# A change to a kernel

A Trainium2 kernel in raw Bass. Each change is traced through the code before it is run; then its result is given, and at the end why.

## The inputs

From the reference program:

~~~python
kernel_name = 'mk_conv_seq_d2_conv_nhwc256_r2_77eefb'
~~~

The reference program's inputs, by name, type and shape:

~~~text
x: float32 [2, 128, 128, 128]
L0_conv_n1_g: float32 [128]
L0_conv_n1_b: float32 [128]
L0_conv_n2_g: float32 [128]
L0_conv_n2_b: float32 [128]
L0_conv_w1: float32 [2, 8, 16, 16]
L0_conv_b1: float32 [2, 8, 16]
L0_conv_w2: float32 [2, 8, 16, 16]
L0_conv_b2: float32 [2, 8, 16]
L0_conv_mw1: float32 [128, 512]
L0_conv_mb1: float32 [512]
L0_conv_mw2: float32 [512, 128]
L0_conv_mb2: float32 [128]
L1_conv_n1_g: float32 [128]
L1_conv_n1_b: float32 [128]
L1_conv_n2_g: float32 [128]
L1_conv_n2_b: float32 [128]
L1_conv_w1: float32 [2, 8, 16, 16]
L1_conv_b1: float32 [2, 8, 16]
L1_conv_w2: float32 [2, 8, 16, 16]
L1_conv_b2: float32 [2, 8, 16]
L1_conv_mw1: float32 [128, 512]
L1_conv_mb1: float32 [512]
L1_conv_mw2: float32 [512, 128]
L1_conv_mb2: float32 [128]
~~~

## The kernel

This version passes the check below. Parts that the changes do not touch are left out, as marked.

~~~python
from contextlib import ExitStack
import numpy as np
import concourse.bass as bass
from concourse import mybir
F32 = mybir.dt.float32
F32R = mybir.dt.float32r
I32 = mybir.dt.int32
ALU = mybir.AluOpType
ACT = mybir.ActivationFunctionType
P = 128
IMAGES, LAYERS = 2, 2
H = W = C = 128
HALF = C // 2
BLOCK = 16
QUART = HALF // 2
# ... lines 16 to 18 left out
KWS = W // 2
ROWS = 4
TILES = H // ROWS
TOK = ROWS * W
GROUP = 4
CGROUPS = C // GROUP
BATCHES = KWS // GROUP
UNITS = 2 * BATCHES + 2
LN_EPS = 1e-5
LAM = 0.01
DC = float(np.sqrt(H * W))
THIRD = float(np.sqrt(3 / 8))
# ... lines 31 to 35 left out
Z_POOL = TILES - 2
BATCH = (2, 4, 4, 5, 5, 5, 4, 3)
PRO_POOL = (0, 2, 2, 2, 2, 3, 1, 1)
# ... lines 39 to 46 stand in the diff
SOON = 24
V_DVE = SOON // 2 + 2
V_ACT = CGROUPS - V_DVE
# ... lines 50 to 57 left out
HELD = TILES - 1
HELD_BANK = (6, 7, 0, 2)
def row_of():
    h = np.arange(P)
    h[:HALF], h[HALF] = np.arange(1, HALF + 1), 0
    return h
def dft_constants():
    n = np.arange(P, dtype=np.float64)
    h = row_of().astype(np.float64)
    turn = 2 * np.pi / P
    scale = 1 / np.sqrt(P)
    k = np.arange(EVEN, dtype=np.float64)
    cos = np.cos(turn * np.outer(n, k)) * scale
# ... lines 71 to 78 stand in the diff
    do = 2 * np.stack([-sin, -cos], 2)[:, :KWS]
    for d in (de, do):
        d[:, 0, 0], d[:, 0, 1] = cos[:, 0], cos[:, KWS]
# ... lines 82 to 88 stand in the diff
    def __init__(self, eng, sem):
        self.eng, self.sem, self.base, self.trip, self.n = eng, sem, 0, None, 0
    def add(self, ins):
        ins.then_inc(self.sem, 1)
        self.n += 1
# ... lines 94 to 101 left out
def afno(nc, x, consts, params, out):
    ctx = ExitStack()
    with ctx:
        top = [(nc.sbuf_base + 63) // 64 * 64]
        def at(name, shape, offset, dtype=F32):
            return nc.alloc_sbuf_tensor_at(name, shape, dtype, offset=offset)
        def size(shape):
            return int(np.prod(shape[1:])) * 4
        def sb(name, shape, dtype=F32):
            offset = top[0]
            top[0] = (offset + size(shape) + 31) // 32 * 32
# ... lines 113 to 115 left out
        work_at = top[0]
        first = sb("first", [P, H, C])
        work_end = top[0]
        arena_at = [0, 0]
        arena = [None, None]
        for i in range(2):
            arena_at[i] = top[0]
# ... lines 123 to 134 stand in the diff
            return paired[(s + 1) % 2]
        def resid_of(s):
# ... lines 137 to 143 stand in the diff
        wraw = sb("wraw", [P, 2, 2, 2, BLOCK])
        vectors = sb("vectors", [P, 4, 2])
        b1v, dcbias = vectors[:, 2, :], vectors[:, 3, :]
        gain64, beta64 = ((vectors[:, i, 0:1], swapped[:, i, 1:2]) for i in range(2))
        b2rep = sb("b2rep", [P, 2, 2, HALF])
        b2cols = sb("b2cols", [P, 2, HALF, 2])
        betarow = sb("betarow", [P, C])
        gain1 = sb("gain1", [P, C])
# ... lines 152 to 155 left out
        rstd = sb("rstd", [P, 2, 4 * ROWS])
        var = sb("var", [P, 4 * ROWS])
        nt0 = sb("nt0", [P, 4 * ROWS])
        xout_at = top[0]
# ... lines 160 to 171 left out
        xnext = at("xnext", [P, 4, ROWS, C], o); o += size(xnext.shape)
        gz = at("gz", [P, 4, ROWS, C], o); o += size(gz.shape)
        hn = at("hn", [P, 2, ROWS, C], o); o += size(hn.shape)
# ... lines 175 to 182 left out
        xlast = at("xlast", [P, 2, ROWS, C], o); o += size(xlast.shape)
# ... lines 184 to 191 left out
        ps = ctx.enter_context(nc.psum_tensor("ps", [P, 8, 512], F32))
# ... lines 193 to 199 left out
        st_pro, z_dve, z_act, z_pool, gz_done, r_done, r_dve = (
            sem(n) for n in ("st_pro", "z_dve", "z_act", "z_pool", "gz_done", "r_done", "r_dve"))
        s1_mm, a_act, a_dve = (sem(n) for n in ("s1_mm", "a_act", "a_dve"))
        s2_mm, m1_mm, m2_mm = sem("s2_mm"), sem("m1_mm"), sem("m2_mm")
        g_out, o_out, v_out, y_done = (sem(n) for n in ("g_out", "o_out", "v_out", "y_done"))
# ... lines 205 to 207 left out
        iw_mm, h2_done, rs_done = sem("iw_mm"), sem("h2_done"), sem("rs_done")
        iw_soon = sem("iw_soon")
        hn_done, t_mm, hi_out, lo_out = sem("hn_done"), sem("t_mm"), sem("hi_out"), sem("lo_out")
# ... lines 211 to 221 left out
        def tile_of(j, r):
            t = 2 * j + r // 2
            return t * -1 + (TILES - 1) if r % 2 else t
# ... lines 225 to 235 left out
        def inverse_std(dve, chain, m2, v, y, t):
# ... lines 237 to 252 left out
            chain.add(dve.scalar_tensor_tensor(y, t, 1.5, y, ALU.add, ALU.mult))
            chain.settle()
        def spectrum_of(n):
            return n if isinstance(n, int) and n < 2 else n - 2
        def place(c):
            return c % HALF, c // HALF
        def evict_a(copy, s, q, g, cg, r):
            dst = spec_of(s)[:, :, q, g ^ q, :, bass.ds(GROUP * cg, GROUP)]
            return copy(dst, ps[:, 2 + r].rearrange("p (i k r) -> p k r i", i=GROUP, r=2))
        def pairs(row):
            return row.rearrange("p (t e) -> p t e", e=2)
        def zrow(s, h):
            return rows_of(s)[:, :, bass.ds(h, 1), :].rearrange("p t h e -> p t (h e)")
        RESID_IN = (16 * 4, 16 * 4, 16 * (TILES - 8))
        def by_row(tile):
# ... lines 268 to 273 stand in the diff
            n = GROUP // 2
            return copy(v_of(s)[:, bass.ds(n * cg, n), :, :], ps[:, r].rearrange("p (t e h) -> p t h e", t=n, e=2))
        def load_weights(eng, p):
            for g in range(2):
                for r in range(2):
                    own_rows = slice(HALF * g + QUART * r, HALF * g + QUART * (r + 1))
                    turn = slice(None, None, -1 if r else 1)
                    for w, q0, q1, h in ((1, 0, 2, g), (0, 0, 1, g), (0, 1, 2, 1 - g)):
                        given_rows = slice(QUART * h, QUART * (h + 1))
                        eng.dma_start(wraw[own_rows, w, :, q0:q1], p["blocks"][given_rows, w, turn, q0:q1]).then_inc(
                            spec_in, 16)
            b2 = p["b2"].unsqueeze(0).to_broadcast([P, 2, 2, HALF])
            eng.dma_start(b2rep[:, :, :, :], b2).then_inc(spec_in, 16)
        @block.sync
        def _(sp):
            def load_vectors(layer):
                p = params[layer]
                halves = p["vectors"].rearrange("(r g i) v q -> g r i v q", r=2, g=2)
                for g in range(2):
                    own_rows = slice(HALF * g, HALF * (g + 1))
                    sp.dma_start(vectors[own_rows, 0:3, :], halves[g]).then_inc(vec_in, 16)
                    sp.dma_start(swapped[own_rows, :, :], halves[1 - g]).then_inc(vec_in, 16)
                sp.dma_start(betarow[0:1, :], p["n1_b"]).then_inc(vec_in, 16)
            def load_gain(layer):
                sp.dma_start(gain1[:, :], params[layer]["n1_g"].to_broadcast([P, C])).then_inc(gain_in, 16)
# ... lines 299 to 308 left out
            for b in range(len(BATCH)):
                lo, hi = at_row[b], at_row[b + 1]
                if lo <= HALF < hi:
                    load_first(b, lo, HALF - lo, lo + 1)
                    sp.dma_start(first[:, HALF, :], source[0][0]).then_inc(row0_in, 16)
# ... lines 314 to 316 left out
            sp.dma_start(cst[:, :CONSTS - MASKS], consts[:, :CONSTS - MASKS]).then_inc(cst_in, 16)
# ... lines 318 to 329 left out
            def put_aside(s, j, r):
                sp.wait_ge(r_done, R_POOL0 + TILES * s + 4 * j + r + 1)
                to = aside[(s + 1) % 2, bass.ds(4 * j + r, 1)].rearrange("t w h c -> w (t h) c")
                sp.dma_start(to, gz[:, r]).then_inc(gz_st[r], 16)
            for s, (layer, _) in enumerate(STEPS):
# ... lines 335 to 365 left out
                for n in range(TILES):
                    sp.wait_ge(ih_mm, CGROUPS * s + n + 1)
# ... lines 368 to 398 left out
        def _(pe):
            def dc_bias(n):
# ... lines 401 to 404 left out
                for q in range(2):
                    if q:
                        pe.wait_ge(dc_mm, 2 * n + 1)
                    for g in range(2):
                        rows_, cols = slice(HALF * g, HALF * g + QUART), slice(HALF * (g ^ q), HALF * (g ^ q) + HALF)
                        mm = pe.matmul(ps[cols, 7, q:q + 1], w1s[rows_, 0, q].rearrange("p r c -> p (r c)"),
                                       beta64[q][rows_], start=(q == 0), stop=True, skip_group_check=True)
                    mm.then_inc(dc_mm, 1)
# ... lines 413 to 422 stand in the diff
                    pe.wait_ge(z_dve, Z_DVE0 + 2 * s)
                else:
                    pe.wait_ge(st_pro, len(BATCH) - 1)
                    for _ in range(12):
                        pe.matmul(ps[:, 2, 0:P], IDENT, FH, start=True, stop=True)
                    pe.wait_ge(z_dve, Z_DVE0)
# ... lines 429 to 443 stand in the diff
                    pe.wait_ge(g_out, 2 * BATCHES * s + g - 1)
                for i in range(GROUP):
                    mm = pe.matmul(ps[:, q, P * i:P * i + P],
                                   spec_of(s)[:, GROUP * b + i, q].rearrange("p g r c -> p (g r c)"), FH,
                                   start=True, stop=True)
                mm.then_inc(s2_mm, 1)
            def mix1(s, p):
                alone = p == 1
                if not alone:
                    pe.wait_ge(g_out, 2 * BATCHES * s + spectrum_of(2 * p + 1) + 1)
                if p:
                    pe.wait_ge(o_out, UNITS * s + 2 * p)
                def quarters(j0, j1, depth, src, dst, kind, start=False):
                    for q in range(2):
                        for g in range(2):
                            own_rows = slice(HALF * g + depth[0], HALF * g + depth[1])
                            cols = slice(HALF * (g ^ q), HALF * (g ^ q) + HALF)
                            to = ps[cols, 2 + q].rearrange("p (j k) -> p j k", j=GROUP)[:, j0:j1]
                            mm = pe.matmul(to[:, :, dst[0]:dst[1]], w1s[own_rows, kind, q].rearrange("p r c -> p (r c)"),
                                           gsb[own_rows, q, j0:j1, src[0]:src[1]], start=start, stop=True,
                                           skip_group_check=True)
# ... lines 465 to 472 stand in the diff
                elif p:
                    mm = sums(0, GROUP, (0, HALF), 0, 1, 2, True)
                else:
                    sums(1, GROUP, (0, HALF), 0, 1, 2, True)
                    sums(0, 1, (0, QUART), 0, 1, 2)
                    for q in range(2):
                        mm = pe.matmul(ps[:, 2 + q, 0:1], IDENT, dcbias[:, q:q + 1], start=False, stop=True,
                                       skip_group_check=True)
                mm.then_inc(m1_mm, 2)
            def mix2(s, p):
                kws = 1 if p == 1 else GROUP
# ... lines 484 to 487 left out
                for q in range(2):
                    pe.wait_ge(o_out, UNITS * s + 2 * p + q + 1)
                    for i in range(kws):
                        at_ = GROUP * HALF * q + HALF * i
                        for c in range(2):
                            for g in range(2):
                                own_rows, k = slice(HALF * g, HALF * (g + 1)), slice(HALF * c, HALF * (c + 1))
                                mm = pe.matmul(ps[k, 4 + 2 * (p % 2) + g, at_:at_ + HALF], osb[own_rows, q, i, k],
                                               w2s[own_rows, q].rearrange("p r c -> p (r c)"), start=True, stop=True)
                mm.then_inc(m2_mm, 2)
            def filter_(s):
                for cg in (CGROUPS // 2 - 2, CGROUPS // 2 - 1):
                    evicted(s, cg)
                pe.wait_ge(x_out, X_CREDIT + TILES * s - (s > 0))
                dft_h(s, 0)
                for cg in (CGROUPS - 2, CGROUPS - 1):
                    evicted(s, cg)
# ... lines 505 to 512 stand in the diff
                    if p == EDGE_PAIR + 1:
                        pe.wait_ge(y_done, (UNITS + 1) * s + 2 * EDGE_PAIR + 2)
                    mix2(s, p)
# ... lines 516 to 523 stand in the diff
                else:
                    pe.wait_ge(v_out, UNITS * s + UNITS - 2)
                    keep_warm(8, 6)
            def edges(s):
                pe.wait_ge(t_edge, s + 1)
                pe.wait_ge(v_out, UNITS * s + 2 * EDGE_PAIR)
                for i, m in enumerate((REVERSE, IDENT)):
                    mm = pe.matmul(ps[:, 6, 0:2 * C], m, tedge[:, i].rearrange("p k c -> p (k c)"),
                                   start=(i == 0), stop=(i == 1))
                mm.then_inc(x_mm, 1)
            def turned(s, cg):
                if cg > SOON + 3:
                    pe.wait_ge(v_act, V_ACT * s + cg // 2 + 1 + (cg - SOON - 3) // 2)
                elif cg % 2:
# ... lines 538 to 540 left out
            def first_pair(s, a, b):
                if a == 0:
                    pe.wait_ge(h2_done, TILES * s)
                    if s:
                        pe.wait_ge(gelu_out, CHUNKS * (TILES * s - 1) + 2)
                for cg in (b - 2, b - 1):
                    turned(s, cg)
                t = slice(GROUP // 2 * a, GROUP // 2 * b)
                for bank, m, h0 in ((6, DE, 0), (7, DO, H - ROWS)):
                    dst = ps[:, bank - (2 if a else 0), 0:ROWS * GROUP * (b - a)]
                    mm = pe.matmul(dst, m, v_of(s)[:, t, h0:h0 + ROWS, :], start=True, stop=True)
                mm.then_inc(iw_soon if a == 0 else iw_mm, 1)
            def idft_h(s):
                pe.wait_ge(y_done, (UNITS + 1) * (s + 1) - 1)
                for cg in range(CGROUPS):
                    if cg == CGROUPS // 2:
# ... lines 557 to 559 left out
                    for i in range(GROUP):
                        ch, q = place(GROUP * cg + i)
                        mm = pe.matmul(ps[:, cg % 4, P * i:P * i + P],
                                       y_of(s)[:, q, ch, :], IH, start=True, stop=True)
                    mm.then_inc(ih_mm, 1)
                    if cg == SOON + 1:
                        first_pair(s, 0, SOON)
            def mlp_bias(s):
                pe.wait_ge(raw_in, RAW_IN * (s // IMAGES + 1))
                for m in range(CHUNKS):
                    mm = pe.matmul(ps[:, 3, m:m + 1], mw1raw[:, P * m:P * m + P], beta2[:, 0:1],
                                   start=(m == 0), stop=(m == CHUNKS - 1), skip_group_check=True)
                mm.then_inc(mlp_b_mm, 1)
            def idft_w(s, p):
                pe.wait_ge(h2_done, TILES * s + 2 * p)
                even = v_of(s)[:, :, bass.ds(p * ROWS, ROWS), :]
                odd = v_of(s)[:, :, bass.ds(p * -ROWS + (H - ROWS), ROWS), :]
                pe.matmul(ps[:, 6], DE, even, start=True, stop=True)
                if isinstance(p, int) and p == PAIRS - 1:
                    dst = ps[:, 7].rearrange("p (t h e) -> p t h e", h=ROWS, e=2)
                    pe.matmul(dst[:, :, 1:], DO, odd[:, :, 1:], start=True, stop=True, skip_group_check=True)
                    mm = pe.matmul(dst[:, :, 0], DE, odd[:, :, 0], start=False, stop=True, skip_group_check=True)
                else:
                    mm = pe.matmul(ps[:, 7], DO, odd, start=True, stop=True)
                mm.then_inc(iw_mm, 1)
            def turn(s, n, r):
                pe.wait_ge(hn_done, TILES * s + n + 1)
                if not (isinstance(n, int) and n < 2):
                    pe.wait_ge(lo_out, TILES * s + n - 1)
                for i in range(ROWS):
                    mm = pe.transpose(ps[:, 4 + r % 2, P * i:P * i + P], hn[:, r % 2, i, :], IDENT)
                mm.then_inc(t_mm, 1)
            def products(layer, r, m, bank):
                h, l = mw1h[:, layer, P * m:P * m + P], mw1l[:, layer, P * m:P * m + P]
                pe.matmul(bank, h, hth[:, r % 2, :], start=True, stop=False)
                pe.matmul(bank, h, htl[:, r % 2, :], start=False, stop=False)
                pe.matmul(bank, l, hth[:, r % 2, :], start=False, stop=True).then_inc(f1_mm, 1)
            def fc1_held(s, m):
                if m == 0:
                    pe.wait_ge(lo_out, TILES * s)
                    pe.wait_ge(v_out, UNITS * s + UNITS - 2)
                products((s - 1) // IMAGES, HELD, m, ps[:, HELD_BANK[m]])
            def fc2_held(s):
                for m in range(CHUNKS):
                    pe.wait_ge(gelu_out, CHUNKS * (TILES * s - 1) + m + 1)
                    for i in range(ROWS):
                        mm = pe.matmul(ps[:, HELD % 2, P * i:P * i + P], gel[:, HELD % 2, m, P * i:P * i + P],
                                       mw2[:, (s - 1) // IMAGES, m, :], start=(m == 0 and i == 0), stop=(m == CHUNKS - 1),
                                       skip_group_check=True)
                mm.then_inc(f2_mm, 1)
            def fc1(s, n, r, m):
                if m == 0:
                    pe.wait_ge(lo_out, TILES * s + n + 1)
# ... lines 613 to 615 left out
            def fc2(s, n, r, m):
# ... lines 617 to 622 left out
                if m == CHUNKS - 1:
                    mm.then_inc(f2_mm, 1)
# ... lines 625 to 627 left out
            def mlp(s):
# ... lines 629 to 652 left out
                def tile(j, r):
                    n = 4 * j + r
                    known = n if isinstance(j, int) else 4
                    for m in range(CHUNKS):
                        if known + 1 < end:
                            fc1(s, n + 1, r + 1, m)
                        fc2(s, n, r, m)
                        if m == 0 and r % 2 == 0 and known + 4 < TILES:
                            idft_w(s, 2 * j + r // 2 + 2)
                        if m == 1 and known + 2 < TILES:
                            turn(s, n + 2, r + 2)
                with pe.Fori(0, TILES // 4 - 2) as j:
# ... lines 665 to 675 left out
                mlp(s)
        @block.scalar
        def _(act):
# ... lines 679 to 684 stand in the diff
                    act.wait_ge(m1_mm, UNITS * s + n - 1)
                act.copy(gsb[:, q].rearrange("p j k -> p (j k)"), ps[:, q]).then_inc(g_out, 1)
            def o_relu(s, n, q, kws=GROUP):
# ... lines 688 to 690 left out
                dst = osb[:, q, 0:kws, :].rearrange("p j k -> p (j k)")
                act.activation(dst, ps[:, 2 + q, 0:P * kws], ACT.Relu, bias=b1v[:, q:q + 1]).then_inc(o_out, 1)
            def v_out_(s, cg, r):
                act.wait_ge(ih_mm, CGROUPS * s + cg + 1)
                evict_v(act.copy, s, cg, r).then_inc(v_act, 1)
            def normal(s, j, r, part):
# ... lines 697 to 701 left out
                for i in (2 * part, 2 * part + 1):
                    row = resid_of(s)[:, bass.ds(ROWS * n + i, 1), :].rearrange("p h c -> p (h c)")
                    ins = act.activation(hn[:, r % 2, i, :], row, ACT.Identity,
                                         bias=shift[:, r // 2, r % 2 * ROWS + i:r % 2 * ROWS + i + 1],
                                         scale=rstd[:, r // 2, r % 2 * ROWS + i:r % 2 * ROWS + i + 1])
                if part:
                    ins.then_inc(hn_done, 1)
            def hi(s, n, r):
                act.wait_ge(t_mm, TILES * s + n + 1)
                act.copy(hth[:, r % 2, :], ps[:, 4 + r % 2]).then_inc(hi_out, 1)
# ... lines 712 to 723 left out
            act.dma_start(cst[:, CONSTS - MASKS:], consts[:, CONSTS - MASKS:]).then_inc(mask_in, 16)
            load_weights(act, params[0])
            for b in range(len(BATCH)):
                act.wait_ge(st_pro, b + 1)
                for t in range(sum(BATCH[:b + 1]) - PRO_ACT[b], sum(BATCH[:b + 1])):
                    for i in range(ROWS):
                        h = t * ROWS + i
                        ins = act.activation(zrow(0, h), pairs(first[:, h, :]), ACT.Identity,
                                             bias=pnm[:, h:h + 1], scale=prs[:, h:h + 1])
                    ins.then_inc(z_act, 1)
            for s in range(len(STEPS)):
# ... lines 735 to 745 stand in the diff
                else:
                    act.wait_ge(early_st, 16 * EARLY)
                for q in range(2):
# ... lines 749 to 788 left out
                def tile(j, r):
                    n = 4 * j + r
                    known = n if isinstance(j, int) else 4
                    for m in range(CHUNKS):
                        if m == 2 and known + 2 < TILES:
                            hi(s, n + 2, (r + 2) % 4)
                        if known + 1 < end:
                            gelu(s, n + 1, (r + 1) % 4, m)
                        if m == 0 and known + 2 < TILES:
                            normal(s, j + (r + 2) // 4, (r + 2) % 4, 1)
                        if m == 3 and known + 3 < TILES:
                            normal(s, j + (r + 3) // 4, (r + 3) % 4, 0)
# ... lines 801 to 809 left out
        def _(dve):
# ... lines 811 to 827 left out
            def chain_step(b, k):
# ... lines 829 to 836 left out
                elif k == CHAIN - 1:
                    ins = dve.scalar_tensor_tensor(pnm[:, own_rows], pst[:, own_rows, 1], -1.0, y, ALU.mult, ALU.mult)
                    ins.then_inc(st_pro, 1)
# ... lines 840 to 851 left out
            for b in range(len(BATCH)):
# ... lines 853 to 856 left out
                for i in range(2 * BATCH[b]):
                    h = ROWS * t0 + 2 * i
                    src = first[:, h:h + 2, :].rearrange("p h c -> p c h")
                    ins = dve.bn_stats(pst[:, h:h + 2, :].rearrange("p h k -> p (h k)"), src)
                    if i == 2 * BATCH[b] - 1:
                        own.add(ins)
# ... lines 863 to 869 left out
            for b in range(len(BATCH)):
                t0 = sum(BATCH[:b])
                for t in range(t0 + PRO_POOL[b], t0 + BATCH[b] - PRO_ACT[b]):
                    for i in range(ROWS):
                        h = ROWS * t + i
                        ins = dve.tensor_scalar(zrow(0, h), pairs(first[:, h, :]), pst[:, h, 1:2], prs[:, h:h + 1],
# ... lines 876 to 884 stand in the diff
                    own.add(dve.tensor_copy(ps[:, 7, C:2 * C], gain1[:, :]))
                    dve.wait_ge(z_dve, Z_DVE0)
                    dve.wait_ge(z_act, sum(PRO_ACT))
# ... lines 888 to 891 left out
                h = slice(ROWS * t, ROWS * t + ROWS)
                tmp = ps[:, 6].rearrange("p (h c) -> p h c", h=ROWS)
                own.add(dve.tensor_tensor(by_row(tmp), ztile(0, ROWS * t), gains(ps[:, 7, C:2 * C]), ALU.mult))
                own.settle()
                dve.tensor_tensor(first[:, h, :], first[:, h, :], tmp, ALU.add).then_inc(r_dve, 1)
            def shrink(s, n, b, q, odd, kws=GROUP):
                dve.wait_ge(m2_mm, UNITS * s + n + 1)
                v, cl = vsb[:, q, :, 0:kws], csb[:, q, :, 0:kws]
                bias = b2cols[:, q].rearrange("p (g i) r -> p g i r", g=2).unsqueeze(3).to_broadcast([P, 2, QUART, kws, 2])
# ... lines 901 to 907 left out
                if kws == 1 or isinstance(b, int) and b == 0:
                    edge = yedge[:, 0 if kws > 1 else 1, :, :, q].rearrange("p r c -> p c r")
                    ins = dve.tensor_tensor(edge, v[:, :, 0], cl[:, :, 0], ALU.subtract)
                    if kws == 1:
                        ins.then_inc(y_done, 1)
# ... lines 913 to 918 left out
                dve.tensor_tensor(dst, v, cl, ALU.subtract).then_inc(y_done, 1)
            def edges(s):
# ... lines 921 to 928 left out
                ins.then_inc(t_edge, 1)
            def edges_out(s):
# ... lines 931 to 933 left out
                for r in range(2):
                    ins = dve.tensor_scalar(dst[:, r], src[:, r], 0.5, None, ALU.mult)
                ins.then_inc(y_done, 1)
            def v_out_(s, cg, r):
                dve.wait_ge(ih_mm, CGROUPS * s + cg + 1)
                evict_v(dve.tensor_copy, s, cg, r).then_inc(v_dve, 1)
            def split_weights(s):
                dve.wait_ge(raw_in, RAW_IN * (s // IMAGES + 1))
                h, l = mw1h[:, s // IMAGES, :], mw1l[:, s // IMAGES, :]
                own.add(dve.tensor_scalar(h, mw1raw[:, :], gain2[:, 0:1], None, ALU.mult))
                own.settle()
                dve.scalar_tensor_tensor(l, mw1raw[:, :], gain2[:, 0:1], h.bitcast(F32),
                                         ALU.mult, ALU.subtract).then_inc(mlp_w, 1)
# ... lines 947 to 949 left out
            def first_sums(s, a, b):
                t = slice(GROUP // 2 * a, GROUP // 2 * b)
                top, low = (by_row(resid_of(s)[:, ROWS * e:ROWS * e + ROWS, :])[:, :, t] for e in range(2))
                even, odd = (ps[:, bank - (2 if a else 0), 0:ROWS * GROUP * (b - a)].rearrange(
                    "p (t h e) -> p h t e", h=ROWS, e=2) for bank in (6, 7))
                return top, low, even, odd
            def h2_evens(s, a, b):
                top, low, even, _ = first_sums(s, a, b)
                own.add(dve.tensor_tensor(top, even, top, ALU.add))
                own.add(dve.tensor_tensor(low, even[:, ::-1], low, ALU.add))
            def h2_odds(s, a, b):
                top, low, _, odd = first_sums(s, a, b)
                own.add(dve.tensor_tensor(top, odd[:, ::-1], top, ALU.add))
                own.add(dve.tensor_tensor(low, low, odd, ALU.subtract))
            def h2(s, i, h):
                dve.wait_ge(iw_mm, PAIRS * s + 2 * i + h + 1)
                last = isinstance(i, int) and 2 * i + h == PAIRS - 1
                top, low = (by_row(resid_of(s)[:, bass.ds(ROWS * (4 * i + 2 * h + e), ROWS), :]) for e in range(2))
                even = ps[:, 6].rearrange("p (t h e) -> p h t e", h=ROWS, e=2)
                odd = ps[:, 7].rearrange("p (t h e) -> p h t e", h=ROWS, e=2)
                own.add(dve.tensor_tensor(top, even, top, ALU.add))
                if last:
                    dve.tensor_tensor(low[:, 0:1], odd[:, 0:1], low[:, 0:1], ALU.add)
                    own.add(dve.tensor_tensor(low[:, 1:], even[:, 2::-1], low[:, 1:], ALU.add))
                    own.settle()
                    dve.tensor_tensor(top[:, 0:3], odd[:, :0:-1], top[:, 0:3], ALU.add)
                    ins = dve.tensor_tensor(low[:, 1:], low[:, 1:], odd[:, 1:], ALU.subtract)
                else:
                    own.add(dve.tensor_tensor(low, even[:, ::-1], low, ALU.add))
                    own.settle()
                    dve.tensor_tensor(top, odd[:, ::-1], top, ALU.add)
                    ins = dve.tensor_tensor(low, low, odd, ALU.subtract)
                ins.then_inc(h2_done, 2)
            def lower(s, n, r):
                dve.wait_ge(hi_out, TILES * s + n + 1)
                dve.tensor_tensor(htl[:, r % 2, :], ps[:, 4 + r % 2], hth[:, r % 2, :].bitcast(F32),
                                  ALU.subtract).then_inc(lo_out, 1)
            def x_new(s, i, r):
# ... lines 988 to 995 left out
                t = resid_of(s)[:, bass.ds(ROWS * n, ROWS), :].rearrange("p h c -> p (h c)")
# ... lines 997 to 1010 left out
            for s in range(len(STEPS)):
# ... lines 1012 to 1015 left out
                if s == 0:
                    for t in range(R_DVE):
                        residual(t)
# ... lines 1019 to 1028 stand in the diff
                    shrink(s, q, 0, q, 0)
                for q in range(2):
                    shrink(s, 2 + q, BATCHES, q, 1, kws=1)
                edges(s)
                def batch(b, odd):
                    for q in range(2):
                        shrink(s, 2 * b + 2 + q, b, q, odd)
# ... lines 1036 to 1039 left out
                with dve.Fori(EDGE_PAIR // 2, BATCHES // 2 - 1) as i:
# ... lines 1041 to 1043 left out
                own.leave(BATCHES // 2 - 1)
# ... lines 1045 to 1060 left out
                def pair(i, h):
# ... lines 1062 to 1081 left out
                    if main:
                        dve.wait_ge(h2_done, TILES * s + 2 * q + 2)
                        for e in range(2):
                            ins = bn(resid_of(s), (4 * i + 2 * h + e) * ROWS, stats[:, h, e * ROWS:(e + 1) * ROWS, :])
                    if nxt and known >= 4:
                        dve.wait_ge(z_new, Z_POOL * s + 2 * q - 6)
                    if nxt:
                        for e in range(2):
                            dve.wait_ge(xn_in[2 * h + e], 16 * ((TILES // 4 - h) * s + i))
                            rows_ = slice((2 + e) * ROWS, (3 + e) * ROWS)
                            ins = bn(xnext[:, 2 * h + e], 0, stats[:, h, rows_, :])
                    if nxt and known == PAIRS:
# ... lines 1094 to 1096 left out
                        for e in range(2):
                            ins = bn(xlast[:, e], 0, stats[:, h, e * ROWS:(e + 1) * ROWS, :])
                    if known == 1:
                        lower(s, 1, 1)
                    if main or nxt:
                        own.add(ins)
                        own.settle()
                        a, b = 0, 4 * ROWS if nxt else 2 * ROWS
                        inverse_std(dve, own, stats[:, h, a:b, 2], var[:, a:b], rstd[:, h, a:b], nt0[:, a:b])
                        dve.scalar_tensor_tensor(shift[:, h, a:b], stats[:, h, a:b, 1], -1.0, rstd[:, h, a:b],
                                                 ALU.mult, ALU.mult).then_inc(rs_done, 1)
                    if nxt and known == PAIRS:
# ... lines 1109 to 1118 stand in the diff
                    if 1 < known <= PAIRS:
                        lower(s, 2 * q - 1, (2 * h - 1) % 4)
                    if known > PAIRS and not last:
# ... lines 1122 to 1144 left out
        def _(pool):
            own = Chain(pool, pool_own)
            def build_spectral(n):
# ... lines 1148 to 1150 left out
                for dst, raw, cols in ((w1s[:, 0], wraw[:, 0], ((0, 1), (1, 0))), (w1s[:, 1], wraw[:, 0], ((1, 0), (0, 2))),
                                       (w1s[:, 2], wraw[:, 0], ((1, 3), (0, 1))), (w1s[:, 3], wraw[:, 0], ((0, 2), (1, 3))),
                                       (w2s[:, :], wraw[:, 1], ((0, 1), (1, 0)))):
                    for col, (j, sign) in enumerate(cols):
                        src = raw[:, j].unsqueeze(2).to_broadcast([P, 2, BLOCKS, BLOCK])
                        m = mask[:, sign, :].unsqueeze(1).unsqueeze(3).to_broadcast([P, 2, BLOCKS, BLOCK])
                        to = dst[:, :, col, :].rearrange("p q (b o) -> p q b o", b=BLOCKS)
                        own.add(pool.tensor_tensor(to, src, m, ALU.mult))
# ... lines 1159 to 1166 stand in the diff
            build_spectral(0)
            for b in range(len(BATCH)):
                pool.wait_ge(st_pro, b + 1)
                for t in range(sum(BATCH[:b]), sum(BATCH[:b]) + PRO_POOL[b]):
                    for i in range(ROWS):
                        h = t * ROWS + i
                        ins = pool.tensor_scalar(zrow(0, h), pairs(first[:, h, :]), prs[:, h:h + 1], pnm[:, h:h + 1],
                                                 ALU.mult, ALU.add)
                    ins.then_inc(z_pool, 1)
# ... lines 1176 to 1179 left out
            for i in range(R_POOL0):
                if i >= 2:
                    pool.wait_ge(r_done, i - 1)
                h0 = ROWS * (R_DVE + i)
                h = slice(h0, h0 + ROWS)
                scale(0, h0, xout[:, i % 2])
                pool.wait_ge(gz_done, i + 1)
                residual(first[:, h, :], first[:, h, :], xout[:, i % 2])
            for s in range(len(STEPS)):
                last = s == len(STEPS) - 1
                if not last and STEPS[s + 1][0] != STEPS[s][0]:
                    pool.wait_ge(gain_in, 16 * 2)
# ... lines 1192 to 1201 stand in the diff
                    t = resid_of(s)[:, bass.ds(ROWS * (4 * j + r), ROWS), :]
                    b = mb2rep[:, :].unsqueeze(1).to_broadcast([P, ROWS, C])
                    if 4 * j + r == HELD and not last:
# ... lines 1205 to 1210 left out
                def scaled(j, r):
                    m = 4 * j + r
                    if m < Z_POOL:
                        pool.wait_ge(z_new, Z_POOL * s + m + 1)
                    else:
# ... lines 1216 to 1222 stand in the diff
                    residual(gz[:, r], xnext[:, r] if m < Z_POOL else xlast[:, r - 2], gz[:, r])
                def biased(n):
                    pool.wait_ge(hn_done, TILES * s + n + 1)
# ... lines 1226 to 1265 left out
        def by_row(w):
            return w.reshape(2, 2, HALF, BLOCK).transpose(2, 0, 1, 3)
# ... lines 1268 to 1286 left out
~~~

## The check

Each version is built for the chip and then run in the instruction-level simulator with its race detector on. The run must end, and the outputs must be finite and agree with the reference within bounds. A version can fail by a data race, a semaphore race, a deadlock, NaN or inf, wrong values, a read of memory that it has not written, or a refusal by the build. The simulator fills memory that was never written with NaN and refuses most reads of bytes that still belong to an earlier tile.

## Change 1, to the kernel above

~~~diff
--- before.py
+++ after.py
@@ -39,8 +39,10 @@
 PRO_ACT = (2, 2, 2, 3, 3, 2, 2, 1)
 CHAIN = 10
 MASKS = 4 * BLOCKS
-CONSTS = 7 * P + MASKS
 EVEN = KWS + 1
+FOLD_E, FOLD_O = EVEN, P - EVEN + KWS // 2
+MASK_AT = 7 * P + FOLD_E + FOLD_O
+CONSTS = MASK_AT + MASKS
 PB = 8
 R_DVE = 20
 EARLY = 13
@@ -71,8 +73,14 @@
     sin = np.sin(turn * np.outer(n, k)) * scale
     fw = np.stack([cos[:, :KWS], -sin[:, :KWS]], 2)
     fw[:, 0, 1] = cos[:, KWS]
-    fh = np.concatenate([np.cos(turn * np.outer(h, k)), np.sin(turn * np.outer(h, k[1:-1]))], 1) * scale
-    k_of = np.concatenate([k, -k[1:-1]])
+    ks = np.concatenate([[0, KWS], np.arange(2, KWS, 2), np.arange(1, KWS, 2)])
+    fh = np.concatenate([np.cos(turn * np.outer(h, ks)), np.sin(turn * np.outer(h, ks[2:]))], 1) * scale
+    k_of = np.concatenate([ks, -ks[2:]])
+    fold_e, fold_o = fh[:HALF, :EVEN].copy(), fh[:HALF, P - FOLD_O:].copy()
+    fold_e[-1] = scale * (ks % 2 == 0)
+    fold_o[:, :KWS // 2] = 0
+    fold_o[-1] = -scale * (np.arange(FOLD_O) < KWS // 2)
+    folds = np.tile(np.concatenate([fold_e, fold_o], 1), (2, 1))
     ih = np.concatenate([np.cos(turn * np.outer(k_of, h[:HALF + 1])),
                          np.sin(turn * np.outer(k_of, -h[HALF + 1:]))], 1) * scale
     de = 2 * np.stack([cos, -sin], 2)[:, :KWS]
@@ -82,7 +90,7 @@
     reverse = (k_of[:, None] % P == -k_of[None] % P).astype(np.float64)
     block = (np.arange(P) % QUART) // BLOCK
     mask = (block[:, None] == np.arange(BLOCKS)[None]).astype(np.float64)
-    parts = [fw.reshape(P, P), fh, ih, de.reshape(P, P).T, do.reshape(P, P).T, np.eye(P), reverse]
+    parts = [fw.reshape(P, P), fh, ih, de.reshape(P, P).T, do.reshape(P, P).T, np.eye(P), reverse, folds]
     sign = np.where(np.arange(P) % HALF < QUART, 1.0, -1.0)[:, None]
     return np.concatenate([*parts, mask, sign * mask, -sign * mask, -mask], 1).astype(np.float32)
 class Chain:
@@ -123,12 +131,15 @@
             arena[i] = sb(f"arena{i}", [P, H, C])
         flat = [a[:, :, :].rearrange("p h c -> p (h c)") for a in arena]
         paired = [a.rearrange("p (t h e) -> p t h e", h=H, e=2) for a in flat]
+        folded = [a.rearrange("p (k o a b d) -> p k o a b d", o=2, a=2, b=2, d=QUART) for a in flat]
         spectra = [a.rearrange("p (k a g b d) -> p k a g b d", a=2, g=2, b=2, d=QUART) for a in flat]
         columns_of = [a.rearrange("p (q c k) -> p q c k", q=2, c=HALF) for a in flat]
         def rows_of(s):
             return paired[s % 2]
         def spec_of(s):
             return spectra[(s + 1) % 2]
+        def folded_of(s):
+            return folded[(s + 1) % 2]
         def y_of(s):
             return columns_of[s % 2]
         def v_of(s):
@@ -137,7 +148,8 @@
             return arena[s % 2]
         cst = sb("cst", [P, CONSTS])
         FW, FH, IH, DE, DO, IDENT, REVERSE = (cst[:, i * P:(i + 1) * P] for i in range(7))
-        mask = cst[:, 7 * P:].rearrange("p (s b) -> p s b", s=4)
+        FOLDS = tuple(cst[:, 7 * P + a:7 * P + b] for a, b in ((0, FOLD_E), (FOLD_E, FOLD_E + FOLD_O)))
+        mask = cst[:, MASK_AT:].rearrange("p (s b) -> p s b", s=4)
         w1s = sb("w1s", [P, 4, 2, 2, QUART])
         w2s = sb("w2s", [P, 2, 2, QUART])
         swapped = sb("swapped", [P, 3, 2])
@@ -268,6 +280,8 @@
             return tile.rearrange("p h (t e) -> p h t e", e=2)
         def ztile(s, h0):
             return rows_of(s)[:, :, bass.ds(h0, ROWS), :].rearrange("p t h e -> p h t e")
+        def zplace(j, r):
+            return (2 * j + r // 2 + TILES // 2) * ROWS if r % 2 else tile_of(j, r) * ROWS
         def gains(g):
             return pairs(g).unsqueeze(1).to_broadcast([P, ROWS, C // 2, 2])
         def evict_v(copy, s, cg, r):
@@ -413,10 +427,8 @@
             def evicted(s, cg):
                 if s == 0:
                     pe.wait_ge(a_act, cg + 1)
-                elif cg % 2:
-                    pe.wait_ge(a_dve, CGROUPS // 2 * (s - 1) + cg // 2 + 1)
-                else:
-                    pe.wait_ge(a_act, CGROUPS + CGROUPS // 2 * (s - 1) + cg // 2 + 1)
+                else:
+                    pe.wait_ge(a_dve, CGROUPS * (s - 1) + cg + 1)
             def dft_w(s):
                 if s:
                     pe.wait_ge(z_new, Z_POOL * s)
@@ -429,15 +441,51 @@
                     pe.wait_ge(z_act, sum(PRO_ACT))
                     pe.wait_ge(z_pool, sum(PRO_POOL))
                 for cg in range(CGROUPS):
-                    if s and cg == 3:
-                        pe.wait_ge(lo_out, TILES * s)
+                    if s:
+                        mirrored(s, cg // 2, cg % 2)
+                        continue
                     if cg >= 4:
                         evicted(s, cg - 4)
                     for i in range(GROUP):
                         mm = pe.matmul(ps[:, 2 + cg % 4, P * i:P * i + P], rows_of(s)[:, (GROUP * cg + i) // 2, :, i % 2], FW,
                                        start=True, stop=True)
                     mm.then_inc(s1_mm, 1)
-            def dft_h(s, n):
+            def mirrored(s, d, sign):
+                if d == 1 and sign:
+                    pe.wait_ge(lo_out, TILES * s)
+                if d >= 2 and not sign:
+                    evicted(s, 2 * d - 3)
+                q, slots = d // 8, slice(HALF, H) if sign else slice(0, HALF)
+                for i in range(GROUP):
+                    for g in range(2):
+                        t = KWS // 2 * q + KWS // 4 * g + GROUP // 2 * (d % 8) + i // 2
+                        mm = pe.matmul(ps[HALF * g:HALF * g + HALF, 2 + 2 * (d % 2) + sign, P * i:P * i + P],
+                                       rows_of(s)[:, t, slots, i % 2], FW, start=(i == 0), stop=True,
+                                       skip_group_check=True)
+                mm.then_inc(s1_mm, 1)
+            def dft_h(s, n, units=(0,)):
+                if s:
+                    g = spectrum_of(n + units[-1])
+                    if g >= 2:
+                        pe.wait_ge(g_out, 2 * BATCHES * s + g - 1)
+                    for i in range(GROUP):
+                        for o in range(2):
+                            for u in units:
+                                q = (n + u) % 2
+                                for x in range(2):
+                                    own_rows = slice(HALF * x, HALF * x + HALF)
+                                    cols = slice(HALF * (x ^ q), HALF * (x ^ q) + HALF)
+                                    dst = slice(P * i, P * i + EVEN) if o == 0 else slice(P * (i + 1) - FOLD_O, P * (i + 1))
+                                    mm = pe.matmul(ps[cols, q, dst],
+                                                   folded_of(s)[own_rows, GROUP * (g // 2) + i, o, q].rearrange(
+                                                       "p r c -> p (r c)"),
+                                                   FOLDS[o][own_rows], start=(i == 0 and o == 0), stop=True,
+                                                   skip_group_check=True)
+                    mm.then_inc(s2_mm, len(units))
+                    return
+                for u in units:
+                    whole_dft_h(s, n + u)
+            def whole_dft_h(s, n):
                 g, q = spectrum_of(n), n % 2
                 b = g // 2
                 if g >= 2:
@@ -465,8 +513,8 @@
                     return mm
                 def sums(j0, j1, depth, even, plus, minus, start=False):
                     quarters(j0, j1, depth, (0, EVEN), (0, EVEN), even, start)
-                    quarters(j0, j1, depth, (1, KWS), (EVEN, P), even)
-                    quarters(j0, j1, depth, (EVEN, P), (1, KWS), plus)
+                    quarters(j0, j1, depth, (2, EVEN), (EVEN, P), even)
+                    quarters(j0, j1, depth, (EVEN, P), (2, EVEN), plus)
                     return quarters(j0, j1, depth, (EVEN, P), (EVEN, P), minus)
                 if alone:
                     mm = sums(0, 1, (QUART, HALF), 1, 3, 0, True)
@@ -505,8 +553,7 @@
                 dft_h(s, 1)
                 pe.wait_ge(spec_done, 1 + s // IMAGES)
                 mix1(s, 0)
-                for q in range(2):
-                    dft_h(s, 4 + q)
+                dft_h(s, 4, (0, 1))
                 for p in range(PAIRED):
                     if p + 1 < PAIRED:
                         mix1(s, p + 1)
@@ -516,8 +563,7 @@
                     if p == EDGE_PAIR:
                         edges(s)
                     if p + 3 < PAIRED:
-                        for q in range(2):
-                            dft_h(s, 2 * p + 6 + q)
+                        dft_h(s, 2 * p + 6, (0, 1))
                 if s:
                     fc1_held(s, 0)
                     fc1_held(s, 1)
@@ -679,6 +725,9 @@
             def a_out(s, q, g, j, r):
                 act.wait_ge(s1_mm, CGROUPS * s + CGROUPS // 2 * q + CGROUPS // 4 * g + 4 * j + r + 1)
                 evict_a(act.copy, s, q, g, 4 * j + r, r).then_inc(a_act, 1)
+            def upper_copy(s, q, j, r):
+                act.wait_ge(s1_mm, CGROUPS * s + CGROUPS // 2 * q + 4 * j + 2 * r + 1)
+                act.copy(hn[:, r].rearrange("p a b -> p (a b)"), ps[:, 2 + 2 * r]).then_inc(a_act, 1)
             def g_copy(s, n, q, first=False):
                 act.wait_ge(s2_mm, 2 * BATCHES * s + spectrum_of(n) + 1)
                 if not first:
@@ -735,11 +784,17 @@
                 if s:
                     act.wait_ge(x_out, X_CREDIT + TILES * s - 1)
                     act.wait_ge(mb2_done, TILES * s)
-                for q in range(2):
-                    for g in range(2):
-                        with act.Fori(0, CGROUPS // 16) as j:
-                            for r in ((0, 2) if s else range(4)):
-                                a_out(s, q, g, j, r)
+                if s == 0:
+                    for q in range(2):
+                        for g in range(2):
+                            with act.Fori(0, CGROUPS // 16) as j:
+                                for r in range(4):
+                                    a_out(s, q, g, j, r)
+                else:
+                    for q in range(2):
+                        with act.Fori(0, CGROUPS // 8) as j:
+                            for r in range(2):
+                                upper_copy(s, q, j, r)
                 if s:
                     for r in range(4):
                         act.wait_ge(gz_st[r], 16 * (TILES // 4) * s)
@@ -876,9 +931,14 @@
                                                 ALU.subtract, ALU.mult)
                     ins.then_inc(z_dve, 1)
             scale_spectral(0)
-            def a_out(s, q, g, j, r):
-                dve.wait_ge(s1_mm, CGROUPS * s + CGROUPS // 2 * q + CGROUPS // 4 * g + 4 * j + r + 1)
-                evict_a(dve.tensor_copy, s, q, g, 4 * j + r, r).then_inc(a_dve, 1)
+            def fold_out(s, q, j, r):
+                dve.wait_ge(a_act, CGROUPS + CGROUPS // 2 * (s - 1) + CGROUPS // 4 * q + 2 * j + r + 1)
+                dve.wait_ge(s1_mm, CGROUPS * s + CGROUPS // 2 * q + 4 * j + 2 * r + 2)
+                upper = hn[:, r].rearrange("p a b -> p (a b)").rearrange("p (i k r) -> p k r i", i=GROUP, r=2)
+                lower_ = ps[:, 3 + 2 * r].rearrange("p (i k r) -> p k r i", i=GROUP, r=2)
+                for o, op in enumerate((ALU.add, ALU.subtract)):
+                    dst = folded_of(s)[:, :, o, q, :, bass.ds(GROUP * (2 * j + r), GROUP)]
+                    dve.tensor_tensor(dst, upper, lower_, op).then_inc(a_dve, 1)
             def residual(t):
                 if t == 0:
                     dve.wait_ge(gain_in, 16)
@@ -1019,10 +1079,9 @@
                     dve.wait_ge(r_done, R_POOL0)
                 else:
                     for q in range(2):
-                        for g in range(2):
-                            with dve.Fori(0, CGROUPS // 16) as j:
-                                for r in (1, 3):
-                                    a_out(s, q, g, j, r)
+                        with dve.Fori(0, CGROUPS // 8) as j:
+                            for r in range(2):
+                                fold_out(s, q, j, r)
                         if q == 0 and s % IMAGES == 0:
                             scale_spectral(s // IMAGES)
                 for q in range(2):
@@ -1109,10 +1168,10 @@
                         x_new(s, i - 1, 0)
                         dve.wait_ge(rs_done, RS * (s + 1))
                         for e in range(2):
-                            h0 = ROWS * tile_of(TILES // 4 - 1, 2 + e)
+                            h0 = zplace(TILES // 4 - 1, 2 + e)
                             for k in range(ROWS):
                                 row = e * ROWS + k
-                                ins = dve.tensor_scalar(zrow(s + 1, h0 + k), pairs(xlast[:, e, k, :]),
+                                ins = dve.tensor_scalar(zrow(s + 1, h0 + (ROWS - 1 - k if e else k)), pairs(xlast[:, e, k, :]),
                                                         rstd[:, h, row:row + 1], shift[:, h, row:row + 1],
                                                         ALU.mult, ALU.add)
                             ins.then_inc(z_dve, 1)
@@ -1159,8 +1218,9 @@
                 own.add(pool.tensor_copy(b2cols[:, :, :, :], b2rep[:, :, :, :].rearrange("p q r c -> p q c r")))
                 own.settle()
                 pool.nop().then_inc(spec_built, 1)
-            def scale(s, h0, tmp):
-                pool.tensor_tensor(by_row(tmp), ztile(s, h0), gains(gain1[:, :]), ALU.mult).then_inc(gz_done, 1)
+            def scale(s, h0, tmp, mirror=False):
+                z = ztile(s, h0)[:, ::-1] if mirror else ztile(s, h0)
+                pool.tensor_tensor(by_row(tmp), z, gains(gain1[:, :]), ALU.mult).then_inc(gz_done, 1)
             def residual(to, xtile, tmp):
                 pool.tensor_tensor(to, xtile, tmp, ALU.add).then_inc(r_done, 1)
             pool.wait_ge(mask_in, 16)
@@ -1192,10 +1252,10 @@
                     build_spectral(STEPS[s + 1][0])
                 pool.wait_ge(mlp_in, MLP_IN * (s // IMAGES + 1))
                 def z_rows(j, r):
-                    h0 = ROWS * tile_of(j, r)
+                    h0 = zplace(j, r)
                     for k in range(ROWS):
                         row = (2 + r % 2) * ROWS + k
-                        ins = pool.tensor_scalar(zrow(s + 1, h0 + k), pairs(xnext[:, r, k, :]), rstd[:, r // 2, row:row + 1],
+                        ins = pool.tensor_scalar(zrow(s + 1, h0 + (ROWS - 1 - k if r % 2 else k)), pairs(xnext[:, r, k, :]), rstd[:, r // 2, row:row + 1],
                                                  shift[:, r // 2, row:row + 1], ALU.mult, ALU.add)
                     ins.then_inc(z_new, 1)
                 def bias(s, j, r):
@@ -1216,7 +1276,7 @@
                         pool.wait_ge(z_dve, Z_DVE0 + 2 * s + m - Z_POOL + 1)
                     if s or m >= 4:
                         pool.wait_ge(gz_st[r], 16 * (TILES // 4 * s + j))
-                    scale(s + 1, ROWS * tile_of(j, r), gz[:, r])
+                    scale(s + 1, zplace(j, r), gz[:, r], r % 2 == 1)
                 def added(j, r):
                     m = 4 * j + r
                     pool.wait_ge(gz_done, R_POOL0 + TILES * s + m + 1)
~~~

### Trace

1. Hunks in order.
 - Constants: FOLD_E = 65, FOLD_O = 128-65+32 = 95, MASK_AT = 896+160 = 1056; `cst` grows by 640 bytes per partition.
 - DFT tables: h-frequencies reordered into `ks`; `folds` added.
 - Views: `folded_of(s)` on arena (s+1)%2; `FOLDS`; the mask slice moves.
 - `zplace`: new rows for odd tiles of the next step's z.
 - PE: `evicted` counts a_dve only for s>0; `mirrored` uses banks 2-5; `dft_h` takes several units on banks 0 and 1; `sums` gets new ranges.
 - ACT: `upper_copy`, bank to `hn`.
 - DVE: `fold_out`, `hn` and PSUM to `folded_of`; the last z rows move.
 - Pool: `scale` with mirror; `z_rows` and `scaled` use `zplace`.

2. Is the fold algebra right? Position m<63 holds h=m+1 and position 127-m holds h=127-m, which sum to 128, so cos takes u+l and sin takes u-l. For m=63 the pair is h=64 and h=0: even k needs x64+x0 (`fold_e[-1] = scale * (ks % 2 == 0)`), and odd k needs x0-x64 = -(u-l), given by `fold_o[-1] = -scale * (...)`. `ks` has 2+31+32 = 65 entries, and the last 95 columns are 32 odd cos plus 63 sin. The algebra holds. `sums` pairs sin columns 65..127 with cos columns 2..64, matching `ks[2:]`.

3. Is accumulation in `dft_h` legal? For i=0, o=0 the start flag clears the bits of the bank on 64 output partitions. The o=0 matmul writes columns 128i..128i+64. The o=1 matmul writes 128i+33..128i+127, adding on 33..64 and overwriting on 65..127, whose bits are clear. Each x writes its own half `HALF * (x ^ q)`, so one row tile serves each bank × quadrant. The Trainium skill's PSUM page gives exactly this rule: add where the bit is set, overwrite where it is clear. No fault here.

4. Counts in the new eviction. `mirrored` increments s1_mm 32 times per step. Group d writes bank 2+2(d%2) for sign 0 and the next bank for sign 1. `upper_copy` for d waits 32s+2d+1, and `fold_out` waits 32s+2d+2 plus a_act 32+16(s-1)+d+1. From d=2 on, PE first waits `evicted(s, 2 * d - 3)`, a_dve >= 32(s-1)+2d-2, meaning both operations of d-2 are done. For d=2 that is 2; for d=8, 14; for d=15, 28. The same wait frees `hn[:, d%2]` for the copy, since ACT then waits for the matmul of d. `filter_` waits for 16 and 32 in total, which is every fold of each half. Bank 5 is still guarded by lo_out at d=1, sign=1.

5. Does `upper_copy` hit `hn` while earlier transposes read it? s1_mm 32s+1 follows those transposes on PE, where matmuls complete in program order, so they are done. Whether `hn` shares bytes with `gsb` cannot be seen, since those lines are left out. DVE reads one PSUM and one SBUF operand, which is legal.

6. Merged units: `dft_h(s, 4, (0, 1))` waits g_out 32s+2, the larger of the two former waits, and adds 2 to s2_mm. The copy of spectrum 3 needs s2_mm 32s+4, so it is met. For p=0 in the loop, n=6 waits g_out 32s+4; the copies need m1_mm 34s+4, supplied by mix1(0) and mix1(1), both already issued. No cycle appears.

7. Where does `zplace` put the rows? Even r: slot 4t with t = 2j+r//2. Odd r: (t+16)·4, reversed. Tile 31-t, row k, goes to slot 64+4t+3-k, so h position 127-m lands in slot 64+m. `mirrored` pairs slots m and 64+m, and `scale` reverses with `[:, ::-1]`. The DVE tail uses slots 60 and 124. The mapping is consistent among writers and readers of z.

8. Who else uses those bytes? `rows_of(s + 1)` is `paired[(s + 1) % 2]`, and `v_of(s)` returns `paired[(s + 1) % 2]`: the same arena. `idft_w(s, p)` reads v rows 4p..4p+3 and, for odd, `bass.ds(p * -ROWS + (H - ROWS), ROWS)`, rows 124-4p..127-4p. Formerly tile pair t wrote rows 4t and 124-4t, exactly the rows that pair p=t had finished reading. Now the odd tile of pair t writes rows 64+4t..67+4t, which belong to p=15-t. `idft_w` is not in the diff.

9. Trips. t=0: Pool writes rows 64..67, read only by p=15. DVE at pair 4 waits `z_new` >= 30s+2, so z tiles 0 and 1 are finished then, while `idft_w(15)` waits h2_done 32s+30. Its data would already be z instead of v. t=15 writes rows 124..127, read by p=0 long before: harmless.

10. Is every middle write ordered against its read? Next-image statistics start at pair 2 (`xn_in` counts from i=1), so write t falls after the rs_done of pair t+2 and is awaited by DVE pair t+4. Read p=15-t is issued after h2(14-t) and awaited by h2(15-t). At t=5 or 6 these meet: t=6 writes rows 88..91 between pairs 8 and 10, and `idft_w(9)` reads rows 88..91 after h2(8). With h2 running zero to two pairs ahead of the statistics, some t of 5 or 6 still has neither access waiting for the other. The exact pair order is partly left out, yet the window spans two pairs, so an overlap remains in each case. Pool and PE are separate engines, so only a semaphore could order them, and no printed wait does.

11. Weighing: algebra, counts and PSUM use hold. The z placement overwrites unread v in the shared arena. Early pairs give ordered but wrong data; middle pairs give an unordered Pool write against a PE read. The race detector should meet that during the run, before any comparison of outputs. The forecast is a data race, with wrong values as the runner-up.

Verdict before the run: it fails with a data race (chance of passing: 4 in 100).

### Result

The version failed with a data race.

~~~text
RaceCondition: Single-core race (core 0)
WRITE(arena1_51) without proper synchronization with prior op READ(arena1_51) which is PE instruction #1740, but this WRITE is only synchronized with PE instructions through #1685.
Prior Instruction I-2918 :  PE Matmult out=[dt.float32@ps_set+3584:[[4096, 128], [1, 512]]] in=[dt.float32@arena1_51_set:R[PE_tmp_2916][[16384, 128], [256, 64], [1, 8]], dt.float32@cst_52_set+512:[[1064, 128], [1, 128]]] start_tensor_calc=True stop_tensor_calc=True tile_size=(128, 128) tile_position=(0, 0)  update:S[iw_mm]++1
Current Instruction I-18033 :  PL TensorScalarPtr wait:S[rs_done]>=9 out=[dt.float32@arena1_51_set+182:[[16384, 128], [256, 64], [1, 2]]] in=[dt.float32@xnext_76_set+512:[[2048, 128], [1, 128]], dt.float32@rstd_65_set+12:[[32, 128], [1, 1]], dt.float32@shift_88_set+12:[[32, 128], [1, 1]]] op0=AluOpType.mult reverse0=False op1=AluOpType.add reverse1=False apply_transpose=False is_tensor_scalar_addr=False is_scalar_tensor_tensor=False is_tensor_tensor_scan=False negate_second_output=False 
~~~

## Trying a fix

Steps 8 to 10 found it: the Pool write at `arena1_51_set+182` is row 91, placed by `zplace` for t=6; PE #1740 is an `idft_w` read through `DO` into bank 7. Natural tile rows restore the old ordering, provided `mirrored` reads the lower half backwards.

~~~diff
--- before.py
+++ after.py
@@ -282,5 +282,5 @@
             return rows_of(s)[:, :, bass.ds(h0, ROWS), :].rearrange("p t h e -> p h t e")
         def zplace(j, r):
-            return (2 * j + r // 2 + TILES // 2) * ROWS if r % 2 else tile_of(j, r) * ROWS
+            return ROWS * tile_of(j, r)
         def gains(g):
             return pairs(g).unsqueeze(1).to_broadcast([P, ROWS, C // 2, 2])
@@ -456,5 +456,5 @@
                 if d >= 2 and not sign:
                     evicted(s, 2 * d - 3)
-                q, slots = d // 8, slice(HALF, H) if sign else slice(0, HALF)
+                q, slots = d // 8, slice(H - 1, HALF - 1, -1) if sign else slice(0, HALF)
                 for i in range(GROUP):
                     for g in range(2):
@@ -1172,5 +1172,5 @@
                             for k in range(ROWS):
                                 row = e * ROWS + k
-                                ins = dve.tensor_scalar(zrow(s + 1, h0 + (ROWS - 1 - k if e else k)), pairs(xlast[:, e, k, :]),
+                                ins = dve.tensor_scalar(zrow(s + 1, h0 + k), pairs(xlast[:, e, k, :]),
                                                         rstd[:, h, row:row + 1], shift[:, h, row:row + 1],
                                                         ALU.mult, ALU.add)
@@ -1219,7 +1219,6 @@
                 own.settle()
                 pool.nop().then_inc(spec_built, 1)
-            def scale(s, h0, tmp, mirror=False):
-                z = ztile(s, h0)[:, ::-1] if mirror else ztile(s, h0)
-                pool.tensor_tensor(by_row(tmp), z, gains(gain1[:, :]), ALU.mult).then_inc(gz_done, 1)
+            def scale(s, h0, tmp):
+                pool.tensor_tensor(by_row(tmp), ztile(s, h0), gains(gain1[:, :]), ALU.mult).then_inc(gz_done, 1)
             def residual(to, xtile, tmp):
                 pool.tensor_tensor(to, xtile, tmp, ALU.add).then_inc(r_done, 1)
@@ -1256,5 +1255,5 @@
                     for k in range(ROWS):
                         row = (2 + r % 2) * ROWS + k
-                        ins = pool.tensor_scalar(zrow(s + 1, h0 + (ROWS - 1 - k if r % 2 else k)), pairs(xnext[:, r, k, :]), rstd[:, r // 2, row:row + 1],
+                        ins = pool.tensor_scalar(zrow(s + 1, h0 + k), pairs(xnext[:, r, k, :]), rstd[:, r // 2, row:row + 1],
                                                  shift[:, r // 2, row:row + 1], ALU.mult, ALU.add)
                     ins.then_inc(z_new, 1)
@@ -1277,5 +1276,5 @@
                     if s or m >= 4:
                         pool.wait_ge(gz_st[r], 16 * (TILES // 4 * s + j))
-                    scale(s + 1, zplace(j, r), gz[:, r], r % 2 == 1)
+                    scale(s + 1, zplace(j, r), gz[:, r])
                 def added(j, r):
                     m = 4 * j + r
~~~

Each z pair t again overwrites rows 4t and 124-4t onward, which the passing version wrote in the same order. `mirrored` then puts row 127-m on output partition m, so the fold operands stay the same. The new risk is a stationary operand with a negative step, which no printed matmul used before. Later faults in `hn` sharing or the merged units could also appear, because the run stopped before the mirrored step. Passing is likely. Chance of passing: 80 in 100.

The patched version was refused by the build.

~~~text
AssertionError: matmul: the stationary operand (lhsT) lowers to [[16384, 128], [-2, 64]], whose free dimension has a negative step; the compiler back end reads the stationary operand back to front, so lhsT cannot be reversed (the compiler back end: "RHS AP cannot have negative stride")
  line 412, in afno: @block.tensor
  line 719, in _: dft_w(s)
  line 445, in dft_w: mirrored(s, cg // 2, cg % 2)
  line 462, in mirrored: mm = pe.matmul(ps[HALF * g:HALF * g + HALF, 2 + 2 * (d % 2) + sign, P * i:P * i + P],
~~~

### A second try, on top of the first

The first try's diagnosis is not contradicted, but its patch fell short: the build refused it before any run. The message names lhsT `[[16384, 128], [-2, 64]]`, the reversed `slots` that the patch put into `mirrored`; a stationary operand may not step backwards. Both halves must therefore ascend, which needs position 127-m in slot 64+m, the change's own z placement. Then v has to move instead. z pair t overwrites rows 4t and 64+4t onward, so `idft_w(p)` must read rows 4p and 64+4p onward. Reversing the last 64 columns of `ih` makes `evict_v` store v that way. `first_pair`, `idft_w`, `h2_odds` and `h2` must follow: the odd sums in PSUM arrive in reversed row order, and at pair 15 position 64 is index 3 instead of 0. DVE already reads PSUM backwards there.

~~~diff
--- before.py
+++ after.py
@@ -83,5 +83,6 @@
     folds = np.tile(np.concatenate([fold_e, fold_o], 1), (2, 1))
     ih = np.concatenate([np.cos(turn * np.outer(k_of, h[:HALF + 1])),
-                         np.sin(turn * np.outer(k_of, -h[HALF + 1:]))], 1) * scale
+                          np.sin(turn * np.outer(k_of, -h[HALF + 1:]))], 1) * scale
+    ih[:, HALF:] = ih[:, :HALF - 1:-1].copy()
     de = 2 * np.stack([cos, -sin], 2)[:, :KWS]
     do = 2 * np.stack([-sin, -cos], 2)[:, :KWS]
@@ -282,5 +283,5 @@
             return rows_of(s)[:, :, bass.ds(h0, ROWS), :].rearrange("p t h e -> p h t e")
         def zplace(j, r):
-            return ROWS * tile_of(j, r)
+            return (2 * j + r // 2 + TILES // 2) * ROWS if r % 2 else tile_of(j, r) * ROWS
         def gains(g):
             return pairs(g).unsqueeze(1).to_broadcast([P, ROWS, C // 2, 2])
@@ -456,5 +457,5 @@
                 if d >= 2 and not sign:
                     evicted(s, 2 * d - 3)
-                q, slots = d // 8, slice(H - 1, HALF - 1, -1) if sign else slice(0, HALF)
+                q, slots = d // 8, slice(HALF, H) if sign else slice(0, HALF)
                 for i in range(GROUP):
                     for g in range(2):
@@ -593,5 +594,5 @@
                     turned(s, cg)
                 t = slice(GROUP // 2 * a, GROUP // 2 * b)
-                for bank, m, h0 in ((6, DE, 0), (7, DO, H - ROWS)):
+                for bank, m, h0 in ((6, DE, 0), (7, DO, HALF)):
                     dst = ps[:, bank - (2 if a else 0), 0:ROWS * GROUP * (b - a)]
                     mm = pe.matmul(dst, m, v_of(s)[:, t, h0:h0 + ROWS, :], start=True, stop=True)
@@ -620,10 +621,10 @@
                 pe.wait_ge(h2_done, TILES * s + 2 * p)
                 even = v_of(s)[:, :, bass.ds(p * ROWS, ROWS), :]
-                odd = v_of(s)[:, :, bass.ds(p * -ROWS + (H - ROWS), ROWS), :]
+                odd = v_of(s)[:, :, bass.ds(p * ROWS + HALF, ROWS), :]
                 pe.matmul(ps[:, 6], DE, even, start=True, stop=True)
                 if isinstance(p, int) and p == PAIRS - 1:
                     dst = ps[:, 7].rearrange("p (t h e) -> p t h e", h=ROWS, e=2)
-                    pe.matmul(dst[:, :, 1:], DO, odd[:, :, 1:], start=True, stop=True, skip_group_check=True)
-                    mm = pe.matmul(dst[:, :, 0], DE, odd[:, :, 0], start=False, stop=True, skip_group_check=True)
+                    pe.matmul(dst[:, :, :ROWS - 1], DO, odd[:, :, :ROWS - 1], start=True, stop=True, skip_group_check=True)
+                    mm = pe.matmul(dst[:, :, ROWS - 1], DE, odd[:, :, ROWS - 1], start=False, stop=True, skip_group_check=True)
                 else:
                     mm = pe.matmul(ps[:, 7], DO, odd, start=True, stop=True)
@@ -1020,6 +1021,6 @@
             def h2_odds(s, a, b):
                 top, low, _, odd = first_sums(s, a, b)
-                own.add(dve.tensor_tensor(top, odd[:, ::-1], top, ALU.add))
-                own.add(dve.tensor_tensor(low, low, odd, ALU.subtract))
+                own.add(dve.tensor_tensor(top, odd, top, ALU.add))
+                own.add(dve.tensor_tensor(low, low, odd[:, ::-1], ALU.subtract))
             def h2(s, i, h):
                 dve.wait_ge(iw_mm, PAIRS * s + 2 * i + h + 1)
@@ -1030,14 +1031,14 @@
                 own.add(dve.tensor_tensor(top, even, top, ALU.add))
                 if last:
-                    dve.tensor_tensor(low[:, 0:1], odd[:, 0:1], low[:, 0:1], ALU.add)
+                    dve.tensor_tensor(low[:, 0:1], odd[:, 3:4], low[:, 0:1], ALU.add)
                     own.add(dve.tensor_tensor(low[:, 1:], even[:, 2::-1], low[:, 1:], ALU.add))
                     own.settle()
-                    dve.tensor_tensor(top[:, 0:3], odd[:, :0:-1], top[:, 0:3], ALU.add)
-                    ins = dve.tensor_tensor(low[:, 1:], low[:, 1:], odd[:, 1:], ALU.subtract)
+                    dve.tensor_tensor(top[:, 0:3], odd[:, 0:3], top[:, 0:3], ALU.add)
+                    ins = dve.tensor_tensor(low[:, 1:], low[:, 1:], odd[:, 2::-1], ALU.subtract)
                 else:
                     own.add(dve.tensor_tensor(low, even[:, ::-1], low, ALU.add))
                     own.settle()
-                    dve.tensor_tensor(top, odd[:, ::-1], top, ALU.add)
-                    ins = dve.tensor_tensor(low, low, odd, ALU.subtract)
+                    dve.tensor_tensor(top, odd, top, ALU.add)
+                    ins = dve.tensor_tensor(low, low, odd[:, ::-1], ALU.subtract)
                 ins.then_inc(h2_done, 2)
             def lower(s, n, r):
@@ -1172,5 +1173,5 @@
                             for k in range(ROWS):
                                 row = e * ROWS + k
-                                ins = dve.tensor_scalar(zrow(s + 1, h0 + k), pairs(xlast[:, e, k, :]),
+                                ins = dve.tensor_scalar(zrow(s + 1, h0 + (ROWS - 1 - k if e else k)), pairs(xlast[:, e, k, :]),
                                                         rstd[:, h, row:row + 1], shift[:, h, row:row + 1],
                                                         ALU.mult, ALU.add)
@@ -1219,6 +1220,7 @@
                 own.settle()
                 pool.nop().then_inc(spec_built, 1)
-            def scale(s, h0, tmp):
-                pool.tensor_tensor(by_row(tmp), ztile(s, h0), gains(gain1[:, :]), ALU.mult).then_inc(gz_done, 1)
+            def scale(s, h0, tmp, mirror=False):
+                z = ztile(s, h0)[:, ::-1] if mirror else ztile(s, h0)
+                pool.tensor_tensor(by_row(tmp), z, gains(gain1[:, :]), ALU.mult).then_inc(gz_done, 1)
             def residual(to, xtile, tmp):
                 pool.tensor_tensor(to, xtile, tmp, ALU.add).then_inc(r_done, 1)
@@ -1255,5 +1257,5 @@
                     for k in range(ROWS):
                         row = (2 + r % 2) * ROWS + k
-                        ins = pool.tensor_scalar(zrow(s + 1, h0 + k), pairs(xnext[:, r, k, :]), rstd[:, r // 2, row:row + 1],
+                        ins = pool.tensor_scalar(zrow(s + 1, h0 + (ROWS - 1 - k if r % 2 else k)), pairs(xnext[:, r, k, :]), rstd[:, r // 2, row:row + 1],
                                                  shift[:, r // 2, row:row + 1], ALU.mult, ALU.add)
                     ins.then_inc(z_new, 1)
@@ -1276,5 +1278,5 @@
                     if s or m >= 4:
                         pool.wait_ge(gz_st[r], 16 * (TILES // 4 * s + j))
-                    scale(s + 1, zplace(j, r), gz[:, r])
+                    scale(s + 1, zplace(j, r), gz[:, r], r % 2 == 1)
                 def added(j, r):
                     m = 4 * j + r
~~~

Rows written by z pair t are again exactly the v rows that inverse pair t has read, so the passing version's waits order them. The stationary operands step forward. Waits, counts and sizes are those of the change. The risks are wrong values from a left-out reader of v or of `IH` that expects the old row order, and a fault in the fold path, which no run has reached yet. All printed readers are mended, so passing is more likely than not. Chance of passing: 84 in 100.

The patched version passed the check.

The run confirms the patched version as a whole, not run on a chip. It cures the fault: v and z now pair the same rows, with no wait added and no part of the change given up. No hunk was tested alone. "Both halves must therefore ascend, which needs position 127-m in slot 64+m" is too strong: position 63-m in slot m, with the lower half in natural order, also lets both ascend.

## Why change 1 failed

An in-place write needs a semaphore path from every earlier reader of its bytes on another engine. Engines synchronise only through semaphores, by the Trainium skill's overview, so a chip could be harmed by this race. Before the change, each z pair overwrote only rows of the v pair with its own number: `h2` waits `iw_mm` for that read, and the later statistics wait `h2_done`. By step 9, t=0 would also replace rows 64..67 before p=15 reads them; the message does not show this, and part of the pair order is left out.

The trace in hindsight. The forecast was right. Step 8 decided it, and step 10 named the tile pair and the read that met. Step 10's "zero to two pairs ahead" and its claim that an overlap remains in each case rested on the left-out pair order, a guess; the result settles t=6 only. The wait count in the message agrees with step 10's placing of write t after the `rs_done` of pair t+2. The possible sharing of `hn` bytes in step 5 did no harm: the patched version keeps those lines and passed the check. The fold algebra, counts and PSUM use of steps 2 to 4 and the merged units of step 6 are also kept in it. Step 9's early overwrite before p=15 is gone there, since rows 64..67 of v are now read by the first pair.

To carry over. When a change moves where one buffer's rows are written in place, list each old reader of those bytes under its other view name, and check for every loop trip that the wait behind the new write still covers that reader.
